# A change to a kernel

A Trainium2 kernel in raw Bass. Each change is traced through the code before it is run; then its result is given, and at the end why.

## The inputs

From the reference program:

~~~python
kernel_name = 'mk_gnn_resnorm_d4_gnn_r32_5db10b'
~~~

The reference program's inputs, by name, type and shape:

~~~text
x: float32 [50000, 64]
src: int32 [50000]
dst: int32 [50000]
edge_attr_2: float32 [50000, 2]
edge_attr_48: float32 [50000, 48]
edge_attr_64: float32 [50000, 64]
edge_weight: float32 [50000]
L0_gnn_W0_1: float32 [64, 64]
L0_gnn_W1_1: float32 [64, 64]
L0_gnn_b1: float32 [64]
L0_gnn_W0_2: float32 [64, 64]
L0_gnn_W1_2: float32 [64, 64]
L0_gnn_b2: float32 [64]
L1_gnn_W1: float32 [48, 64]
L1_gnn_b1: float32 [64]
L1_gnn_W2: float32 [64, 64]
L1_gnn_b2: float32 [64]
L1_gnn_W3: float32 [64, 64]
L1_gnn_b3: float32 [64]
L1_gnn_W4: float32 [64, 64]
L1_gnn_b4: float32 [64]
L2_gnn_W: float32 [64, 64]
L2_gnn_al: float32 [64, 1]
L2_gnn_ar: float32 [64, 1]
L3_gnn_Wq: float32 [3, 64, 64]
L3_gnn_bq: float32 [3, 64]
L3_gnn_Wk: float32 [3, 64, 64]
L3_gnn_bk: float32 [3, 64]
L3_gnn_Wv: float32 [3, 64, 64]
L3_gnn_bv: float32 [3, 64]
L3_gnn_We: float32 [3, 64, 2]
L3_gnn_Wskip: float32 [3, 64, 64]
L3_gnn_bskip: float32 [3, 64]
L3_gnn_gamma: float32 [3, 64]
L3_gnn_beta: float32 [3, 64]
~~~

## The kernel

This version passes the check below. Parts that the changes do not touch are left out, as marked.

~~~python
import concourse.bass as bass
from concourse import mybir
from contextlib import ExitStack, contextmanager
F32 = mybir.dt.float32
I32 = mybir.dt.int32
U32 = mybir.dt.uint32
BF16 = mybir.dt.bfloat16
ALU = mybir.AluOpType
ACT = mybir.ActivationFunctionType
AX = mybir.AxisListType
N = 50000
P = 125
T = N // P
D = 64
W = D + 1
H = 3
F3 = D + 3
# ... lines 18 to 35 left out
def ahead(eng, first, second, nb=NB):
# ... lines 37 to 71 left out
class Chain:
    def __init__(self, eng, sem, per, start=0):
        self.eng, self.sem, self.per, self.start = eng, sem, per, start
    def at(self, b):
# ... lines 76 to 82 left out
class Program:
# ... lines 84 to 87 left out
    def sem(self, ctx, name):
# ... lines 89 to 91 left out
        if nth == len(mine):
            mine.append(self.keep.enter_context(self.nc.semaphore(f"{name}{nth}")))
        return mine[nth]
    def pool_dma_sem(self, name):
        self.count += 1
        return self.keep.enter_context(self.nc.semaphore(f"{name}_{self.count}"))
# ... lines 98 to 108 left out
    def sb(self, ctx, name, shape, dt=F32):
        self.count += 1
        return ctx.enter_context(self.nc.sbuf_tensor(f"{name}_{self.count}", shape, dt))
    def ps(self, ctx, name, shape):
        self.count += 1
        return ctx.enter_context(self.nc.psum_tensor(f"{name}_{self.count}", shape, F32))
# ... lines 115 to 118 left out
def wide(ap, shape):
    return ap.to_broadcast(shape)
def setup(k, keep, span):
    nc, a, sb, sem = k.nc, k.a, k.sb, k.sem
# ... lines 123 to 135 left out
    k.ident = sb(keep, "ident", [P, P])
    k.ones = sb(keep, "ones", [P, P])
    x_all = sb(span, "x_all", [P, T, D])
    with k.stage() as ctx:
# ... lines 140 to 166 left out
        s_x, s_y, s_hv = sem(ctx, "s_x"), sem(ctx, "s_y"), sem(ctx, "s_hv")
# ... lines 168 to 172 left out
        with nc.Block() as block:
            @block.sync
            def _(sp):
# ... lines 176 to 185 left out
                for i in range(XN):
                    sp.wait_ge(s_y, i + 1)
# ... lines 188 to 196 left out
            def _(dve):
# ... lines 198 to 261 left out
                for i in range(XN):
                    q = slice(i * XT, (i + 1) * XT)
                    dve.tensor_tensor(x_all[:, q, :], x_all[:, q, :], wide(k.dinv[:, q].unsqueeze(2), [P, XT, D]), ALU.mult).then_inc(s_y, 1)
# ... lines 265 to 299 left out
class Edges:
# ... lines 301 to 321 left out
    def pool(self, pool, agg):
        k = self.k
        def gather(b, h, r):
# ... lines 325 to 327 left out
            for index, _, _, now in self.gathers:
                pool.tensor_copy(now[:, h, :], cols(index, b)).then_inc(self.s_index, 1)
# ... lines 330 to 406 left out
def filter_edges(k, table):
    nc, a, sb, sem, ps = k.nc, k.a, k.sb, k.sem, k.ps
    HC = HALF * P
    with k.stage() as ctx:
# ... lines 411 to 436 left out
        with nc.Block() as block:
# ... lines 438 to 456 left out
            def _(pe):
                pe.wait_ge(s_w, 8 * 16)
                pe.transpose(pT[0:D, 0, 0:D], w3[:, :], k.ident[0:D, 0:D]).then_inc(s_w34, 1)
# ... lines 460 to 498 left out
            def _(act):
                def body(b, h, r):
# ... lines 501 to 507 left out
                    act.activation(act_in[:, :, :], act_in[:, :, :], ACT.Exp, scale=0.5).then_inc(s_a, 1)
# ... lines 509 to 542 left out
def segment_softmax(k, logits, heads):
    nc, sb, sem = k.nc, k.sb, k.sem
    with k.stage() as ctx:
# ... lines 546 to 553 left out
        with nc.Block() as block:
            @block.vector
            def _(dve):
# ... lines 557 to 559 left out
                for i in range(heads):
# ... lines 561 to 573 left out
                    dve.tensor_tensor(one, one, full[:, :], ALU.subtract).then_inc(s_ready, 1)
# ... lines 575 to 587 left out
    nc, a, sb, sem = k.nc, k.a, k.sb, k.sem
# ... lines 589 to 658 left out
def transformer_logits(k, kept, logits, table):
    nc, a, sb, sem, ps = k.nc, k.a, k.sb, k.sem, k.ps
    HC = HALF * P
    with k.stage() as ctx:
# ... lines 663 to 673 left out
        s_w, s_fold, s_ea, s_v, s_kept, s_T, s_Ts, s_U, s_dot, s_c = (
            sem(ctx, n) for n in ("s_w", "s_fold", "s_ea", "s_v", "s_kept", "s_T", "s_Ts", "s_U", "s_dot", "s_c"))
        with nc.Block() as block:
# ... lines 677 to 700 left out
            def _(pe):
# ... lines 702 to 705 left out
                pe.wait_ge(s_c, 4)
# ... lines 707 to 728 left out
            def _(dve):
                dve.memset(kept[:, :, D + 2:D + 3], 1.0).then_inc(s_c, 1)
                dve.memset(farT[D:D + 1, :, :], 1.0).then_inc(s_c, 1)
                dve.wait_ge(s_ea, 16)
                dve.tensor_copy(kept[:, :, D:D + 2], ea[:, :].rearrange("p (t f) -> p t f", f=2)).then_inc(s_c, 1)
                dve.wait_ge(s_fold, 1)
                dve.tensor_copy(fold[:, :], pU[0:D + 1, 0, 0:W3]).then_inc(s_c, 1)
                dve.wait_ge(s_c, 4)
# ... lines 737 to 750 left out
S = 100
K = 128
TILES = N // S
# ... lines 754 to 760 left out
    sb = k.sb
# ... lines 762 to 773 left out
def windows(k):
    nc, a, sb, sem, ps = k.nc, k.a, k.sb, k.sem, k.ps
    GR = TILES // J
    with k.stage() as ctx:
# ... lines 778 to 808 left out
        at = lambda t, g: bass.IndirectOffsetOnAxis(ap=t[:, g:g + 1].bitcast(U32), axis=0)
        with nc.Block() as block:
            @block.gpsimd
            def _(pool):
# ... lines 813 to 815 left out
                for g in range(GR):
                    pool.indirect_dma_start(row_i[:, g, :], None, a["dst"].rearrange("(p t) -> p t", t=T), at(where_i, g)).then_inc(s_row, 16)
                pool.wait_ge(s_start, 1)
                one = lambda t: t.rearrange("(e o) -> e o", o=1)
                for g in range(GR):
                    for out, src in ((src_i, one(a["src"])), (dst_i, one(a["dst"])), (wgt, one(a["edge_weight"])), (attr, a["edge_attr_2"])):
                        pool.indirect_dma_start(out[:, g, :], None, src, at(start_i, g)).then_inc(s_win, 16)
# ... lines 823 to 829 left out
            def _(pe):
# ... lines 831 to 834 left out
                for g in range(GR):
                    for t in (srcf[:, g, :], dstf[:, g, :], wgt[:, g, :], attr[:, g, :].rearrange("j (e f) -> j f e", f=2)[:, 0, :],
# ... lines 837 to 839 left out
                        pe.transpose(pT[n % 2][:, 0:J], t, k.ident[:, :]).then_inc(s_t, 1)
                        n += 1
                for c in range(T // S):
                    pe.wait_ge(s_tc, n - 1)
                    pe.transpose(pT[n % 2][0:S, 0:P], k.dinv[:, c * S:(c + 1) * S], k.ident[:, :]).then_inc(s_t, 1)
# ... lines 845 to 849 left out
            def _(dve):
# ... lines 851 to 861 left out
                dve.tensor_scalar(diag[:, :], k.ident[:, :], dlast[:, 0:1], None, ALU.mult).then_inc(s_diag, 1)
# ... lines 863 to 904 left out
    def __init__(self, k, ctx, table, width=D):
# ... lines 906 to 925 left out
class Norm:
    def __init__(self, k, ctx, newton=False):
# ... lines 928 to 935 left out
    def first(self, dve, link, r, h):
# ... lines 937 to 958 left out
    def newton_steps(self, pool, h, nth, done):
# ... lines 960 to 966 left out
        for n, step in enumerate(steps):
# ... lines 968 to 970 left out
            pool.wait_ge(self.s_step, done * len(steps) + n + 1)
        pool.sem_inc(self.s_std, 1)
def window_cheb(k, xs, table, w0, w1, bias, outs, skip=None):
    nc, a, sb, sem, ps = k.nc, k.a, k.sb, k.sem, k.ps
    with k.stage() as ctx:
# ... lines 976 to 991 left out
        s_w, s_v, s_xT, s_xTs, s_aTs, s_hot, s_B, s_Bused, s_y, s_one, s_v2, s_leftused = (sem(ctx, n) for n in names)
        s_in = [sem(ctx, "s_in") for _ in range(2)]
        s_left = [sem(ctx, "s_left") for _ in range(2)]
        s_out = [sem(ctx, "s_out") for _ in range(2)]
        with nc.Block() as block:
            @block.sync
            def _(sp):
# ... lines 999 to 1005 left out
                def store(b, h, r):
                    sp.wait_ge(s_y, b + 1)
                    for t, o in zip(y, outs):
                        sp.dma_start(nodes(o, b), t[:, h, :, :]).then_inc(s_out[h], 16)
# ... lines 1010 to 1013 left out
                for h in range(2):
                    sp.wait_ge(s_out[h], 16 * len(outs) * WB // 2)
# ... lines 1016 to 1071 left out
            def _(dve):
# ... lines 1073 to 1082 left out
                def combine(b, h, r):
# ... lines 1084 to 1090 left out
                    if skip is None:
                        if started(r):
                            dve.wait_ge(s_out[h], r * (16 * len(outs)))
                        dve.tensor_scalar(y[0][:, h, :, :], z[:, h, :, :], 0.0, None, ALU.max)
                        c.link(dve.scalar_tensor_tensor(y[1][:, h, :, :], z[:, h, :, :], 0.0, dinv, ALU.max, ALU.mult))
                        dve.sem_inc(s_y, 1)
# ... lines 1097 to 1102 left out
                def finish(b, h, r):
                    c2.at(b)
                    if started(r):
                        dve.wait_ge(s_out[h], r * 16)
                    norm.second(dve, c2.link, z[:, h, :, :], h, y[0][:, h, :, :], b + 1)
                    dve.sem_inc(s_y, 1)
# ... lines 1109 to 1113 left out
def window_filter(k, x, out):
    nc, a, sb, sem, ps = k.nc, k.a, k.sb, k.sem, k.ps
# ... lines 1116 to 1118 left out
    with k.stage() as ctx:
# ... lines 1120 to 1152 left out
        (s_w, s_w34, s_fold, s_we, s_one, s_two, s_v, s_Z, s_E, s_H, s_G, s_soft, s_used, s_msg, s_hot,
         s_Gused, s_rstd, s_y, s_mv, s_out, s_tick, s_low, s_exp, s_ln) = (sem(ctx, n) for n in names)
# ... lines 1155 to 1158 left out
        with nc.Block() as block:
            @block.sync
            def _(sp):
# ... lines 1162 to 1186 left out
                sp.wait_ge(s_out, 16 * WB // 2)
# ... lines 1188 to 1197 left out
            def _(pe):
                pe.wait_ge(s_w, 8 * 16)
                pe.transpose(pZ[0:D, 0, 0:D], w3[:, :], k.ident[0:D, 0:D]).then_inc(s_w34, 1)
# ... lines 1201 to 1241 left out
            def _(act):
# ... lines 1243 to 1248 left out
                def finish(b, h, r):
                    if h == 1:
                        act.wait_ge(s_rstd, r + 1)
                        if started(r):
                            act.wait_ge(s_out, r * 16)
                        for u in range(2 * U):
                            ins = act.activation(y[:, u // U, u % U, :], z[:, u // U, u % U, :], ACT.Identity, bias=shift[:, u:u + 1], scale=rstd[:, u:u + 1])
                        ins.then_inc(s_y, 1)
                        act.wait_ge(s_y, r + 1)
                        act.dma_start(pair(r), y[:, :, :, :].rearrange("i h u d -> i (h u) d")).then_inc(s_out, 16)
                stagger(act, WB, (1, softplus), (-2, finish))
            @block.vector
            def _(dve):
# ... lines 1262 to 1299 left out
                def one_hots(b, h, r):
                    if started(r):
                        dve.wait_ge(s_G, b - 1)
                    dve.tensor_tensor(hot[:, h, :, :], wide(k.iota_s[:, :].unsqueeze(1), [K, U, S]),
                                      wide(k.w_rel[:, bass.ds(b * U, U)].unsqueeze(2), [K, U, S]), ALU.is_equal).then_inc(s_hot, 1)
                def combine(b, h, r):
# ... lines 1306 to 1309 left out
                    if started(r):
                        dve.wait_ge(s_y, r)
# ... lines 1312 to 1339 left out
def attention(k, x, out):
    nc, a, sb, sem, ps = k.nc, k.a, k.sb, k.sem, k.ps
    B = 10
    HB = B // 2
    NBATCH = TILES // B
    GT = 2 * B
    NG = TILES // GT
    RB, XB = 6, 6
    LB = 3
    STEPS = NBATCH + LB + 2
    with k.stage() as ctx:
# ... lines 1351 to 1367 left out
        relp = sb(ctx, "relp", [GT, NG, K])
        cont = sb(ctx, "cont", [GT, NG, K + 1])
        pen = sb(ctx, "pen", [GT, NG, K + 1])
# ... lines 1371 to 1378 left out
        names = ("s_w", "s_load", "s_pen", "s_oh", "s_al", "s_dot", "s_S", "s_T", "s_m", "s_exp", "s_sums", "s_P", "s_Ps", "s_hot", "s_msg", "s_A",
                 "s_aTs", "s_B", "s_Bused", "s_var", "s_rstd", "s_ln", "s_std", "s_y", "s_out", "s_v", "s_used")
        (s_w, s_relp, s_pen, s_hotT, s_er, s_E, s_logit, s_LT, s_shifted, s_exp, s_al, s_alT, s_alpha, s_hot, s_ra, s_A,
         s_aT, s_B, s_z, s_var, s_rstd, s_ln, s_scale, s_y, s_out, s_v, s_el) = (sem(ctx, n) for n in names)
# ... lines 1383 to 1386 left out
        with nc.Block() as block:
            @block.sync
            def _(sp):
# ... lines 1390 to 1404 left out
                sp.wait_ge(s_out, 16 * NG)
# ... lines 1406 to 1415 left out
            def _(pe):
# ... lines 1417 to 1430 left out
                def turn_alpha(g):
                    pe.wait_ge(s_al, g + 1)
                    pe.transpose(pL[:, K:K + GT], al[:, :], k.ident[0:GT, 0:GT]).then_inc(s_alT, 1)
# ... lines 1434 to 1450 left out
                for st in range(STEPS):
                    b = st - LB
# ... lines 1453 to 1462 left out
            def _(act):
                act.preload_act_table_set("natural_log_exp_and_others")
                def exps(g):
                    act.wait_ge(s_shifted, g + 1)
                    act.activation(ex[:, :], ex[:, :], ACT.Exp).then_inc(s_exp, 1)
# ... lines 1468 to 1478 left out
                def root(g):
# ... lines 1480 to 1482 left out
                    act.activation(rstd[:, g % 2, :], rstd[:, g % 2, :], ACT.Exp, scale=-0.5).then_inc(s_rstd, 1)
                def normalise(g):
                    act.wait_ge(s_scale, g + 1)
                    if g:
                        act.wait_ge(s_out, 16 * g)
                    for u in range(GT):
                        ins = act.activation(y[:, u, :], z[:, g % 2, u // B, u % B, :], ACT.Identity, bias=shift[:, g % 2, u:u + 1], scale=rstd[:, g % 2, u:u + 1])
                    ins.then_inc(s_y, 1)
                    act.wait_ge(s_y, g + 1)
                    act.dma_start(tiles(out, g * GT, GT), y[:, :, :]).then_inc(s_out, 16)
                for st in range(STEPS):
                    b = st - LB
                    if b >= 2 and b % 2 == 0:
                        root(b // 2 - 1)
                    if st % 2 == 0 and 2 <= st <= NBATCH:
                        exps(st // 2 - 1)
# ... lines 1499 to 1502 left out
                    if b >= 2 and b % 2 == 0:
                        normalise(b // 2 - 1)
            @block.vector
            def _(dve):
                v = Chain(dve, s_v, 0)
                v.at(0)
                link = v.link
                dve.wait_ge(s_w, 48)
                def node_terms(b):
# ... lines 1512 to 1514 left out
                    link(dve.tensor_tensor(eprod[:, b % 2, :, :], xg[:, b % XB, :, :], wide(war[:, :].unsqueeze(1), [S, B, D]), ALU.mult))
# ... lines 1516 to 1519 left out
                def one_hots(b):
                    if b >= 2:
                        dve.wait_ge(s_A, 2 * b - 2)
                    dve.tensor_tensor(hot[:, b % 2, :, :], wide(k.iota_s[:, :].unsqueeze(1), [K, B, S]),
                                      wide(k.w_rel[:, b * B:(b + 1) * B].unsqueeze(2), [K, B, S]), ALU.is_equal).then_inc(s_hot, 1)
                def edge_terms(b):
                    dve.wait_ge(s_rows[b % RB], 16 * B * (b // RB + 1))
                    link(dve.tensor_tensor(prod[:, b % 2, :, :], rows[:, b % RB, :, :], wide(wal[:, :].unsqueeze(1), [K, B, D]), ALU.mult))
# ... lines 1528 to 1535 left out
                def maxima(g):
# ... lines 1537 to 1540 left out
                    dve.tensor_tensor(ex[:, :], lt, full[:, :], ALU.subtract).then_inc(s_shifted, 1)
# ... lines 1542 to 1549 left out
                def weigh(b):
                    g = b // 2
                    dve.wait_ge(s_alpha, g + 1)
                    if b >= 2:
                        dve.wait_ge(s_A, 2 * b - 2)
                    dve.tensor_tensor(ra[:, b % 2, :, :], rows[:, b % RB, :, :], wide(alpha[:, g % 2, (b % 2) * B:(b % 2 + 1) * B].unsqueeze(2), [K, B, D]), ALU.mult).then_inc(s_ra, 1)
                def combine(b):
                    g = b // 2
                    dve.wait_ge(s_B, b + 1)
                    if g >= 2:
                        dve.wait_ge(s_y, g - 1)
# ... lines 1561 to 1589 left out
                for st in range(STEPS):
                    b = st - LB
                    if 1 <= b <= NBATCH:
                        combine(b - 1)
                    if 0 <= b < NBATCH:
                        weigh(b)
# ... lines 1596 to 1610 left out
def transformer(k, x, out):
    nc, a, sb, sem, ps = k.nc, k.a, k.sb, k.sem, k.ps
    HD = H * D
    Q = 4
    QUADS, PAIRS = TILES // Q, TILES // 2
    GT = 20
    GP, NG = GT // 2, TILES // GT
    UT = 10
# ... lines 1619 to 1625 stand in the diff
        rows = sb(ctx, "rows", [K, RQ, Q, F3])
        rowsT = sb(ctx, "rowsT", [F3, 2, Q, K])
        xg = sb(ctx, "xg", [S, XG, GT, W])
        hotT = sb(ctx, "hotT", [S, 2, UT * K])
        hot = sb(ctx, "hot", [K, 2, UT, S])
        xd = sb(ctx, "xd", [K, 2, 2, W])
        prod = sb(ctx, "prod", [K, 2, 2, H, W])
        logits = sb(ctx, "logits", [K, 2, H, GT])
        alpha = sb(ctx, "alpha", [K, 2, H, GT])
        value = sb(ctx, "value", [K, VP, 2, HD])
# ... lines 1636 to 1638 left out
        cen = sb(ctx, "cen", [S, 2, GT, D])
        sq = sb(ctx, "sq", [S, 2, GT, D])
        mean, ssq, rstd, tmp = (sb(ctx, n, [S, 2, GT]) for n in ("mean", "ssq", "rstd", "tmp"))
        cont = sb(ctx, "cont", [H * GT, NG, K + 1])
        pen = sb(ctx, "pen", [H * GT, NG, K + 1])
        top, full, ex, run, al = (sb(ctx, n, [H * GT, K]) for n in ("top", "full", "ex", "run", "al"))
        wq = sb(ctx, "wq", [D, H, W])
        wk = sb(ctx, "wk", [D, H, F3])
# ... lines 1647 to 1652 stand in the diff
        relp = o[0:H * GT, :, :, :].rearrange("p a b c -> p (a b c)")[:, 0:NG * K].rearrange("p (g e) -> p g e", e=K)
        pR = ps(ctx, "pR", [F3, 512])
        pY = [ps(ctx, "pY", [K, 2, 512]) for _ in range(2)]
        pD = ps(ctx, "pD", [K, 512])
        pO = ps(ctx, "pO", [S, 512])
        pX = ps(ctx, "pX", [K, 512])
        names = ("s_w", "s_one", "s_fold", "s_c", "s_pen", "s_load", "s_attr", "s_R", "s_Rs", "s_oh", "s_hot", "s_dot", "s_U", "s_Z", "s_Vs", "s_ready", "s_S",
                 "s_T", "s_m", "s_exp", "s_al", "s_P", "s_Ps", "s_msg", "s_xT", "s_xTs", "s_O", "s_Oused", "s_v", "s_zc", "s_stack", "s_var", "s_rstd",
                 "s_std", "s_sums", "s_part", "s_leftused", "s_kept", "s_y", "s_out", "s_ln")
        (s_w, s_one, s_fold, s_c, s_pen, s_relp, s_attr, s_R, s_Rs, s_hotT, s_hot, s_D, s_Ds, s_Y, s_value, s_prod, s_L, s_LT, s_shift, s_exp, s_al, s_alT,
         s_alpha, s_vw, s_X, s_Xs, s_O, s_Os, s_v, s_cen, s_sq, s_var, s_rstd, s_norm, s_gam, s_next, s_oused, s_res, s_y, s_out, s_ln) = (sem(ctx, n) for n in names)
        s_rows = [k.pool_dma_sem("s_rows") for _ in range(RQ)]
        s_rel, s_xg = [sem(ctx, "s_rel") for _ in range(2)], [sem(ctx, n) for n in ("s_in", "s_in", "s_left", "s_left")]
        loads = [(late[D:W, i, :], a["L3_gnn_beta"][i, :].unsqueeze(0)) for i in range(H - 1)]
        loads.append((beta[:, :], a["L3_gnn_beta"][H - 1, :].partition_broadcast(S)))
        for i in range(H):
            loads += [(wq[:, i, 0:D], a["L3_gnn_Wq"][i, :, :]), (wq[:, i, D:W], a["L3_gnn_bq"][i, :].unsqueeze(1)),
                      (wk[:, i, 0:D], a["L3_gnn_Wk"][i, :, :]), (wk[:, i, D:D + 2], a["L3_gnn_We"][i, :, :]),
                      (wk[:, i, D + 2:F3], a["L3_gnn_bk"][i, :].unsqueeze(1)),
                      (nat[:, i, 0:D], a["L3_gnn_Wv"][i, :, :]), (nat[:, i, D:D + 2], a["L3_gnn_We"][i, :, :]),
                      (nat[:, i, D + 2:F3], a["L3_gnn_bv"][i, :].unsqueeze(1)),
# ... lines 1674 to 1692 stand in the diff
        def turned_x(st):
            return sum(n_x(i) is not None for i in range(st))
        with nc.Block() as block:
            @block.sync
            def _(sp):
                for t, w in loads:
                    sp.dma_start(t, w).then_inc(s_w, 16)
                for i in range(H):
# ... lines 1701 to 1707 left out
                def load_x(g):
                    if g >= XG:
                        sp.wait_ge(s_res, g - XG + 1)
# ... lines 1711 to 1714 left out
                for st in range(STEPS):
                    if st % GP == 7 and st // GP + 1 < NG:
                        load_x(st // GP + 1)
                    if st % UP == 1 and 1 <= st // UP < NU - 1:
                        load_rel(st // UP + 1)
                sp.wait_ge(s_out, 16 * NG)
            @block.gpsimd
            def _(pool):
# ... lines 1723 to 1731 left out
                def scale_and_add(g, i):
                    c, t = cen[:, g % 2, :, :], sq[:, g % 2, :, :]
                    n = norms.index((g, i)) + 1
                    pool.wait_ge(s_norm, n)
                    pool.tensor_tensor(c, c, wide(gamma[:, i, :].unsqueeze(1), [S, GT, D]), ALU.mult).then_inc(s_gam, 1)
                    pool.wait_ge(s_gam, scaled.index((g, i)) + 1)
                    if i < H - 1:
                        pool.tensor_tensor(t, c, o[:, g % 2, :, (i + 1) * D:(i + 2) * D], ALU.add).then_inc(s_next, 1)
                        if i == H - 2:
                            pool.wait_ge(s_next, scaled.index((g, i)) + 1)
                            pool.sem_inc(s_oused, 1)
                    else:
                        pool.tensor_tensor(c, c, wide(beta[:, :].unsqueeze(1), [S, GT, D]), ALU.add).then_inc(s_next, 1)
                for q in range(RQ):
                    gather(q)
# ... lines 1747 to 1753 stand in the diff
            def _(pe):
# ... lines 1755 to 1765 stand in the diff
                    if q:
                        pe.wait_ge(s_Rs, q)
                    for u in range(Q):
                        ins = pe.transpose(pR[:, u * K:(u + 1) * K], rows[:, q % RQ, u, :], k.ident128[:, :])
                    ins.then_inc(s_R, 1)
                def spread(p):
                    pe.wait_ge(s_hotT, p // UP + 1)
                    pe.wait_ge(s_xg[p // GP % XG], 16 * (p // GP // XG + 1))
                    if p:
                        pe.wait_ge(s_Ds, p)
                    for i in range(2):
                        t = 2 * p + i
                        ins = pe.matmul(pD[:, i * W:(i + 1) * W], hotT[:, p // UP % 2, t % UT * K:(t % UT + 1) * K], xg[:, p // GP % XG, t % GT, :], start=True, stop=True)
                    ins.then_inc(s_D, 1)
                def products(p):
# ... lines 1781 to 1783 left out
                    for i in range(2):
                        t = 2 * p + i
                        ins = pe.matmul(pY[p % 2][:, i, 0:Y3 + HD], rowsT[:, t // Q % 2, t % Q, :], wyv[:, :], start=True, stop=True)
                    ins.then_inc(s_Y, 1)
                def turn_x(q, st):
                    if q:
                        pe.wait_ge(s_Xs, q)
                    if st >= GP:
                        pe.wait_ge(s_shift, min(st // GP, NG))
                    if st >= GP + 2:
                        pe.wait_ge(s_alpha, min((st - 2) // GP, NG))
                    for u in range(Q):
                        t = q * Q + u
                        ins = pe.transpose(pX[0:W, u * S:(u + 1) * S], xg[:, t // GT % XG, t % GT, :], k.ident[0:S, 0:S])
                    ins.then_inc(s_X, 1)
                def sums(p):
# ... lines 1800 to 1802 left out
                    if p:
                        pe.wait_ge(s_Os, p)
                    for i in range(2):
                        t = 2 * p + i
                        pe.matmul(pO[:, i * HD:(i + 1) * HD], hot[:, p // UP % 2, t % UT, :], vw[:, p % 2, i, :], start=True, stop=False)
                        ins = pe.matmul(pO[:, i * HD:(i + 1) * HD], xT[:, t // Q % 2, t % Q, :], ws[:, :], start=False, stop=True)
                    ins.then_inc(s_O, 1)
                def turn_logits(g):
                    pe.wait_ge(s_L, (g + 1) * GP)
                    if g:
                        pe.wait_ge(s_alpha, g)
                    done = turned_x(g * GP + GP)
                    if done:
                        pe.wait_ge(s_Xs, done)
                    pe.transpose(pX[0:H * GT, 0:K], logits[:, g % 2, :, :].rearrange("e i u -> e (i u)"), k.ident128[:, :]).then_inc(s_LT, 1)
                def turn_alpha(g):
                    pe.wait_ge(s_al, g + 1)
                    pe.wait_ge(s_shift, g + 1)
                    done = turned_x(g * GP + GP + 2)
                    if done:
                        pe.wait_ge(s_Xs, done)
                    pe.transpose(pX[:, K:K + H * GT], al[:, :], k.ident[0:H * GT, 0:H * GT]).then_inc(s_alT, 1)
                turn_rows(0)
                for st in range(STEPS):
                    p = st - LB
                    if st % 2 == 0 and st // 2 + 1 < QUADS:
                        turn_rows(st // 2 + 1)
                    if st < PAIRS:
                        spread(st)
                    g, n = divmod(st, GP)
                    if n == 0 and 1 <= g <= NG:
                        turn_logits(g - 1)
                    if n == 2 and 1 <= g <= NG:
                        turn_alpha(g - 1)
                    if 0 <= p < PAIRS:
                        sums(p)
                    if st < PAIRS:
# ... lines 1840 to 1843 left out
            def _(act):
                act.preload_act_table_set("natural_log_exp_and_others")
                act.wait_ge(s_fold, 1)
                act.activation(wyv[:, 0:Y3], pY[0][0:F3, 0, 0:Y3], ACT.Copy)
                act.activation(wyv[:, Y3:Y3 + HD], pY[1][0:F3, 0, 0:HD], ACT.Copy).then_inc(s_c, 1)
# ... lines 1849 to 1858 left out
                def copy_value(p):
# ... lines 1860 to 1862 left out
                    act.activation(value[:, p % VP, :, :], pY[p % 2][:, :, Y3:Y3 + HD], ACT.Copy).then_inc(s_value, 1)
# ... lines 1864 to 1868 left out
                def copy_out(p):
                    act.wait_ge(s_O, p + 1)
                    g, t = p // GP, 2 * p % GT
                    if g >= 2:
                        act.wait_ge(s_oused, g - 1)
                    act.activation(o[:, g % 2, t:t + 2, :].rearrange("i u d -> i (u d)"), pO[:, 0:2 * HD], ACT.Copy).then_inc(s_Os, 1)
                def exps(g):
                    act.wait_ge(s_shift, g + 1)
                    act.activation(ex[:, :], ex[:, :], ACT.Exp, scale=float(D) ** -0.5).then_inc(s_exp, 1)
                def copy_alpha(g):
                    act.wait_ge(s_alT, g + 1)
                    if g >= 2:
# ... lines 1881 to 1889 stand in the diff
                    act.activation(rstd[:, g % 2, :], ssq[:, g % 2, :], ACT.Ln).then_inc(s_ln, 1)
                    act.wait_ge(s_ln, n)
                    act.activation(rstd[:, g % 2, :], rstd[:, g % 2, :], ACT.Exp, scale=-0.5).then_inc(s_rstd, 1)
                def store(g):
                    act.wait_ge(s_y, g + 1)
                    act.dma_start(tiles(out, g * GT, GT), cen[:, g % 2, :, :]).then_inc(s_out, 16)
                copy_rows(0)
                for st in range(STEPS):
                    p = st - LB
                    if st % 2 == 0 and st // 2 + 1 < QUADS:
                        copy_rows(st // 2 + 1)
                    if st < PAIRS:
                        copy_spread(st)
                    g, n = divmod(st, GP)
                    if n == 2 and 1 <= g <= NG:
# ... lines 1905 to 1924 stand in the diff
                dve.wait_ge(s_relp, 16 * H)
                dve.wait_ge(s_pen, 1)
                dve.tensor_tensor(cont[:, :, 1:K], relp[:, :, 1:K], relp[:, :, 0:K - 1], ALU.is_equal).then_inc(s_pen, 1)
                dve.wait_ge(s_pen, 2)
                dve.tensor_scalar(pen[:, :, :], cont[:, :, :], -1.0, BIG, ALU.add, ALU.mult).then_inc(s_pen, 1)
                dve.wait_ge(s_fold, 1)
                dve.wait_ge(s_w, 16 * len(loads))
                dve.tensor_copy(ws[:, :], pO[0:W, 0:HD]).then_inc(s_pen, 1)
                dve.wait_ge(s_pen, 4)
                dve.tensor_tensor(ws[D:W, D:HD], ws[D:W, D:HD], late[D:W, :, :].rearrange("o i d -> o (i d)"), ALU.add).then_inc(s_c, 1)
                v = Chain(dve, s_v, 0)
                v.at(0)
# ... lines 1937 to 1940 left out
                def one_hots(u):
                    if u >= 2:
                        dve.wait_ge(s_O, (u - 1) * UP)
                    dve.tensor_tensor(hot[:, u % 2, :, :], wide(k.iota_s[:, :].unsqueeze(1), [K, UT, S]),
                                      wide(k.w_rel[:, u * UT:(u + 1) * UT].unsqueeze(2), [K, UT, S]), ALU.is_equal).then_inc(s_hot, 1)
                def dots(p):
                    g, t = p // GP, 2 * p % GT
                    dve.wait_ge(s_value, p + 1)
                    dve.wait_ge(s_Ds, p + 1)
                    if g >= 2 and p % GP == 0:
                        dve.wait_ge(s_LT, g - 1)
                    if p >= 2:
                        dve.wait_ge(s_L, p - 1)
                    dve.tensor_tensor(prod[:, p % 2, :, :, :], pY[p % 2][:, :, 0:Y3].rearrange("e u (i d) -> e u i d", i=H),
                                      wide(xd[:, p % 2, :, :].unsqueeze(2), [K, 2, H, W]), ALU.mult).then_inc(s_prod, 1)
                    dve.wait_ge(s_prod, p + 1)
                    dve.tensor_reduce(logits[:, g % 2, :, t:t + 2].rearrange("e i u -> e u i"), prod[:, p % 2, :, :, :], AX.X, ALU.add).then_inc(s_L, 1)
                def maxima(g):
# ... lines 1959 to 1962 left out
                    dve.tensor_tensor(ex[:, :], lt, full[:, :], ALU.subtract).then_inc(s_shift, 1)
# ... lines 1964 to 1970 left out
                    dve.tensor_tensor(al[:, :], ex[:, :], top[:, :], ALU.mult).then_inc(s_al, 1)
                def weigh(p):
                    g, t = p // GP, 2 * p % GT
                    dve.wait_ge(s_alpha, g + 1)
                    dve.wait_ge(s_value, p + 1)
                    if p >= 2:
                        dve.wait_ge(s_O, p - 1)
                    for i in range(2):
# ... lines 1979 to 2005 stand in the diff
                    b = g % 2
                    v_, r, t = ssq[:, b, :], rstd[:, b, :], tmp[:, b, :]
                    dve.wait_ge(s_rstd, summed.index((g, i)) + 1)
                    link(dve.tensor_tensor(t, r, r, ALU.mult))
# ... lines 2010 to 2017 stand in the diff
                    if st % UP == 2 and st // UP + 1 < NU:
# ... lines 2019 to 2039 stand in the diff
    link(dve.tensor_scalar(mean, mean, 1.0 / D, None, ALU.mult))
    link(dve.tensor_tensor(r, r, wide(mean.unsqueeze(2), [P, G, D]), ALU.subtract))
    link(dve.tensor_tensor(tmp, r, r, ALU.mult))
    link(dve.tensor_reduce(var, tmp, AX.X, ALU.add))
    link(dve.tensor_scalar(var, var, 1.0 / D, eps, ALU.mult, ALU.add))
    dve.sem_inc(s_var, 1)
    dve.wait_ge(s_std, nth)
    link(dve.reciprocal(var, var))
    link(dve.tensor_tensor(out, r, wide(var.unsqueeze(2), [P, G, D]), ALU.mult))
def node_pass(k, kind, xs, agg_used, weights, bias, outs, skip=None):
    nc, a, sb, sem, ps = k.nc, k.a, k.sb, k.sem, k.ps
# ... lines 2051 to 2053 left out
    with k.stage() as ctx:
# ... lines 2055 to 2066 left out
        pO = ps(ctx, "pO", [P, G * D])
        s_w, s_v, s_f, s_T, s_Ts, s_O, s_var, s_std, s_y, s_stack, s_a = (
            sem(ctx, n) for n in ("s_w", "s_v", "s_f", "s_T", "s_Ts", "s_O", "s_var", "s_std", "s_y", "s_stack", "s_a"))
        s_in = [sem(ctx, "s_in") for _ in range(2)]
        s_out = [sem(ctx, "s_out") for _ in range(2)]
        n_in = 1 + (xs is not None) + (skip is not None)
        n_w = len(weights) + (bias is not None) + (kind == "filter")
        with nc.Block() as block:
            @block.sync
            def _(sp):
# ... lines 2077 to 2088 left out
                def store(b, h, r):
                    sp.wait_ge(s_y, b + 1)
                    for t, o in zip(y, outs):
                        sp.dma_start(rows(o[0], b, o[1]), t[:, h, :, :]).then_inc(s_out[h], 16)
                ahead(sp, load, store)
                for h in range(2):
                    sp.wait_ge(s_out[h], 16 * len(outs) * NB // 2)
            if product:
                @block.tensor
                def _(pe):
                    pe.wait_ge(s_w, 16 * n_w)
                    def transposes(b, h, r):
# ... lines 2101 to 2104 left out
                        for u in range(G):
                            ins = pe.transpose(pT[:, u // HALF, (u % HALF) * P:(u % HALF + 1) * P], stack[:, h, u, :], k.ident[:, :])
                        ins.then_inc(s_T, 1)
                    def products(b, h, r):
# ... lines 2109 to 2112 left out
                        for u in range(G):
                            last = bias is None
                            ins = pe.matmul(pO[:, u * D:(u + 1) * D], stackT[:, u // HALF, (u % HALF) * P:(u % HALF + 1) * P], w[:, :], start=True, stop=last)
                            if not last:
                                ins = pe.matmul(pO[:, u * D:(u + 1) * D], k.ones[0:1, :], brow[:, :], start=False, stop=True)
# ... lines 2118 to 2135 left out
            def _(dve):
                first = Chain(dve, s_f, {"attend": 3, "filter": 1}.get(kind, 1))
                c = Chain(dve, s_v, {"cheb1": 2, "cheb2": 9, "filter": 11, "attend": 9}[kind])
                dve.wait_ge(s_w, 16 * n_w)
                def stacking(b, h, r):
                    first.at(b)
                    dve.wait_ge(s_in[h], r * (16 * n_in) + 16 * n_in)
                    if kind == "filter":
                        first.link(dve.tensor_tensor(left[:, h, :, :], left[:, h, :, :], agg[:, h, :, 0:D], ALU.add))
                    elif kind == "attend":
                        den = stat[:, 2, :]
                        first.link(dve.tensor_scalar(den, agg[:, h, :, D], 1e-30, None, ALU.max))
                        first.link(dve.reciprocal(den, den))
                        first.link(dve.tensor_tensor(stack[:, h, :, :], agg[:, h, :, 0:D], wide(den.unsqueeze(2), [P, G, D]), ALU.mult))
                    else:
                        first.link(dve.scalar_tensor_tensor(stack[:, h, :, D:2 * D], agg[:, h, :, 0:D], -1.0, wide(cols(k.dinv, b).unsqueeze(2), [P, G, D]), ALU.mult, ALU.mult))
                    first.end()
                    dve.sem_inc(s_stack, 1)
                def rest(b, h, r):
                    c.at(b)
                    po = pO[:, :].rearrange("p (u d) -> p u d", d=D)
                    if product:
                        dve.wait_ge(s_O, b + 1)
                    if started(r):
                        dve.wait_ge(s_out[h], r * (16 * len(outs)))
                    if kind == "cheb1":
                        c.link(dve.tensor_scalar(y[0][:, h, :, :], po, 0.0, None, ALU.max))
                        dve.sem_inc(s_a, 1)
                        c.link(dve.tensor_tensor(y[1][:, h, :, :], y[0][:, h, :, :], wide(cols(k.dinv, b).unsqueeze(2), [P, G, D]), ALU.mult))
                    elif kind == "filter":
                        norm_steps(k, dve, c.link, left[:, h, :, :], tmp[:, :, :], stat, s_var, s_std, b + 1, y[0][:, h, :, :])
                        c.link(dve.tensor_tensor(tmp[:, :, :], y[0][:, h, :, :], wide(arow[:, :].unsqueeze(1), [P, G, D]), ALU.mult))
# ... lines 2168 to 2173 left out
                    dve.sem_inc(s_y, 1)
                    c.end()
                ahead(dve, stacking, rest)
def transformer_nodes(k, x, agg3, out):
    nc, a, sb, sem, ps = k.nc, k.a, k.sb, k.sem, k.ps
    HC = HALF * P
    with k.stage() as ctx:
        agg = sb(ctx, "agg", [P, 2, G, H, F3])
        xin = sb(ctx, "xin", [P, 2, G, W])
        aggT = sb(ctx, "aggT", [F3, H, P])
        aggT2 = sb(ctx, "aggT2", [F3, H, P])
        xT = sb(ctx, "xT", [W, P])
        xT2 = sb(ctx, "xT2", [W, P])
        nat = sb(ctx, "nat", [D, H, F3 + W])
        wv = sb(ctx, "wv", [F3, H, D])
# ... lines 2189 to 2197 left out
        pT = [ps(ctx, "pT", [F3, 512]) for _ in range(2)]
        pO = [ps(ctx, "pO", [P, 512]) for _ in range(2)]
        names = ("s_w", "s_wT", "s_wc", "s_v", "s_f", "s_T", "s_Ts", "s_O", "s_Oc", "s_var", "s_std", "s_y", "s_stack", "s_one", "s_part", "s_o3")
        s_w, s_wT, s_wc, s_v, s_f, s_T, s_Ts, s_O, s_Oc, s_var, s_std, s_y, s_stack, s_one, s_part, s_o3 = (sem(ctx, n) for n in names)
        s_in = [sem(ctx, "s_in") for _ in range(2)]
        s_out = [sem(ctx, "s_out") for _ in range(2)]
        aT, xTs = [aggT, aggT2], [xT, xT2]
        with nc.Block() as block:
            @block.sync
            def _(sp):
                for i in range(H):
                    for t, src in ((nat[:, i, 0:D], a["L3_gnn_Wv"][i, :, :]), (nat[:, i, D:D + 2], a["L3_gnn_We"][i, :, :]),
                                   (nat[:, i, D + 2:F3], a["L3_gnn_bv"][i, :].unsqueeze(1)),
                                   (nat[:, i, F3:F3 + D], a["L3_gnn_Wskip"][i, :, :]), (nat[:, i, F3 + D:F3 + W], a["L3_gnn_bskip"][i, :].unsqueeze(1)),
# ... lines 2212 to 2217 left out
                def store(b, h, r):
                    sp.wait_ge(s_y, b + 1)
                    sp.dma_start(rows(out, b, D), y[:, h, :, :]).then_inc(s_out[h], 16)
                ahead(sp, load, store)
                for h in range(2):
                    sp.wait_ge(s_out[h], 16 * NB // 2)
            @block.tensor
            def _(pe):
                pe.wait_ge(s_w, 16 * 7 * H)
                for i in range(H):
                    if i:
                        pe.wait_ge(s_wc, 2 * i)
                    pe.transpose(pT[0][0:F3, 0:D], nat[:, i, 0:F3], k.ident[0:D, 0:D])
                    pe.transpose(pT[1][0:W, 0:D], nat[:, i, F3:F3 + W], k.ident[0:D, 0:D]).then_inc(s_wT, 1)
                pe.wait_ge(s_wc, 2 * H)
                def body(b, h, r):
                    pe.wait_ge(s_stack, b + 1)
                    def turn(u):
# ... lines 2236 to 2239 left out
                        for j in range(H):
                            pe.transpose(pT[i][:, j * P:(j + 1) * P], agg[:, h, u, j, :], k.ident[:, :])
                        pe.transpose(pT[i][0:W, H * P:H * P + P], xin[:, h, u, :], k.ident[:, :]).then_inc(s_T, 1)
                    def product(u):
# ... lines 2244 to 2248 left out
                        pe.matmul(pO[i][:, 0:H * D], xTs[i][:, :], ws[:, :], start=True, stop=False, skip_group_check=True)
                        for j in range(H):
                            ins = pe.matmul(pO[i][:, j * D:(j + 1) * D], aT[i][:, j, :], wv[:, j, :], start=False, stop=True, skip_group_check=True)
# ... lines 2252 to 2259 left out
            def _(act):
                for i in range(H):
                    act.wait_ge(s_wT, i + 1)
                    act.activation(wv[:, i, :], pT[0][0:F3, 0:D], ACT.Copy).then_inc(s_wc, 1)
                    act.activation(ws[:, i * D:(i + 1) * D], pT[1][0:W, 0:D], ACT.Copy).then_inc(s_wc, 1)
                def body(b, h, r):
                    for u in range(G + 1):
# ... lines 2267 to 2275 left out
                        if u:
# ... lines 2277 to 2280 left out
                            act.activation(o3[:, u - 1, :], pO[i][:, 0:H * D], ACT.Copy).then_inc(s_Oc, 1)
# ... lines 2282 to 2286 left out
            def _(dve):
                first = Chain(dve, s_f, 3)
# ... lines 2289 to 2291 left out
                def stacking(b, h, r):
                    first.at(b)
                    dve.wait_ge(s_in[h], r * 32 + 32)
                    first.link(dve.tensor_scalar(den[:, :, :], agg[:, h, :, :, F3 - 1], 1e-30, None, ALU.max))
                    first.link(dve.reciprocal(den[:, :, :], den[:, :, :]))
                    first.link(dve.tensor_tensor(agg[:, h, :, :, :], agg[:, h, :, :, :], wide(den[:, :, :].unsqueeze(3), [P, G, H, F3]), ALU.mult))
                    first.end()
                    dve.sem_inc(s_stack, 1)
                def rest(b, h, r):
# ... lines 2301 to 2313 left out
                    if started(r):
                        dve.wait_ge(s_out[h], r * 16)
                    norm_steps(k, dve, c.link, s, tmp[:, :, :], stat, s_var, s_std, b * (H + 1) + H + 1, y[:, h, :, :])
                    dve.sem_inc(s_y, 1)
# ... lines 2318 to 2325 left out
        k.scaled = table("scaled", D)
# ... lines 2327 to 2384 left out
~~~

## The check

Each version is built for the chip and then run in the instruction-level simulator with its race detector on. The run must end, and the outputs must be finite and agree with the reference within bounds. A version can fail by a data race, a semaphore race, a deadlock, NaN or inf, wrong values, a read of memory that it has not written, or a refusal by the build. The simulator fills memory that was never written with NaN and refuses most reads of bytes that still belong to an earlier tile.

## Change 1, to the kernel above

~~~diff
--- before.py
+++ after.py
@@ -1619,7 +1619,7 @@
     UP, NU = UT // 2, TILES // UT
     RQ, VP, XG = 3, 16, 4
     LB = 14
-    CHAIN = LB + GP
+    CHAIN = LB + GP + 1
     Y3 = H * W
     STEPS = PAIRS + LB + 20
     with k.stage() as ctx:
@@ -1647,6 +1647,7 @@
         nat = sb(ctx, "nat", [D, H, F3 + W])
         wyv = sb(ctx, "wyv", [F3, Y3 + HD])
         ws = sb(ctx, "ws", [W, HD])
+        centring = sb(ctx, "centring", [D, D])
         late = sb(ctx, "late", [W, H - 1, D])
         gamma = sb(ctx, "gamma", [S, H, D])
         beta = sb(ctx, "beta", [S, D])
@@ -1674,19 +1675,13 @@
                       (nat[:, i, F3:F3 + D], a["L3_gnn_Wskip"][i, :, :]), (nat[:, i, F3 + D:F3 + W], a["L3_gnn_bskip"][i, :].unsqueeze(1)),
                       (gamma[:, i, :], a["L3_gnn_gamma"][i, :].partition_broadcast(S))]
         tiles = lambda dram, t, n: dram.rearrange("(j i) d -> i j d", i=S)[:, t:t + n, 0:D]
-        def norm_at(st, first):
-            g, n = divmod(st - CHAIN - first, GP)
-            found = []
-            for back in range(2):
-                if 0 <= g - back < NG:
-                    i, rest = divmod(n + back * GP, 4)
-                    if rest == 0 and i < H + 1:
-                        found.append((g - back, i))
-            return found
-        centred = [x_ for st in range(STEPS) for x_ in norm_at(st, 0)]
-        summed = [x_ for st in range(STEPS) for x_ in norm_at(st, 1)]
-        norms = [x_ for st in range(STEPS) for x_ in norm_at(st, 2) if x_[1] < H]
-        scaled = [x_ for st in range(STEPS) for x_ in norm_at(st, 3) if x_[1] < H]
+        PIECES = {"mean": {1: 3, 2: 9, 3: 14}, "centre": {1: 4, 2: 10, 3: 16}, "square": {0: -1, 1: 4, 2: 10, 3: 16},
+                  "variance": {0: 0, 1: 6, 2: 11, 3: 17}, "scale": {0: 1, 1: 7, 2: 12, 3: 18}}
+        def due(what, st):
+            return [(g, i) for i, at in PIECES[what].items() for g, rest in [divmod(st - CHAIN - at, GP)] if rest == 0 and 0 <= g < NG]
+        centred, squared, summed, normed = ([x_ for st in range(STEPS) for x_ in due(what, st)] for what in ("centre", "square", "variance", "scale"))
+        norms = [x_ for x_ in normed if x_[1] < H]
+        scaled = norms
         def n_x(st):
             q, odd = divmod(st - LB + 1, 2)
             return q if not odd and 0 <= q < QUADS else None
@@ -1747,7 +1742,7 @@
                 for st in range(STEPS):
                     if st % 2 == 0 and st // 2 + RQ < QUADS:
                         gather(st // 2 + RQ)
-                    for g, i in norm_at(st, 3):
+                    for g, i in due("scale", st):
                         if i < H:
                             scale_and_add(g, i)
             @block.tensor
@@ -1755,11 +1750,16 @@
                 pe.wait_ge(s_w, 16 * len(loads))
                 for i in range(H):
                     pe.matmul(pY[0][0:F3, 0, i * W:(i + 1) * W], wk[:, i, :], wq[:, i, :], start=True, stop=True)
-                    pe.transpose(pY[1][0:F3, 0, i * D:(i + 1) * D], nat[:, i, 0:F3], k.ident[0:D, 0:D])
-                    ins = pe.transpose(pO[0:W, i * D:(i + 1) * D], nat[:, i, F3:F3 + W], k.ident[0:D, 0:D])
+                    if i:
+                        pe.transpose(pY[1][0:F3, 0, i * D:(i + 1) * D], nat[:, i, 0:F3], k.ident[0:D, 0:D])
+                        ins = pe.transpose(pO[0:W, i * D:(i + 1) * D], nat[:, i, F3:F3 + W], k.ident[0:D, 0:D])
+                    else:
+                        pe.wait_ge(s_c, 1)
+                        pe.matmul(pY[1][0:F3, 0, 0:D], nat[:, 0, 0:F3], centring[:, :], start=True, stop=True)
+                        pe.matmul(pO[0:W, 0:D], nat[:, 0, F3:F3 + W], centring[:, :], start=True, stop=True)
                 ins.then_inc(s_fold, 1)
                 pe.wait_ge(s_one, 2)
-                pe.wait_ge(s_c, 2)
+                pe.wait_ge(s_c, 3)
                 def turn_rows(q):
                     pe.wait_ge(s_rows[q % RQ], 16 * Q * (q // RQ + 1))
                     pe.wait_ge(s_attr, q + 1)
@@ -1881,9 +1881,16 @@
                         act.wait_ge(s_vw, (g - 1) * GP)
                     act.activation(alpha[:, g % 2, :, :].rearrange("e i u -> e (i u)"), pX[:, K:K + H * GT], ACT.Copy).then_inc(s_alpha, 1)
                 def square(g, i):
-                    n = centred.index((g, i)) + 1
-                    act.wait_ge(s_cen, n)
-                    act.activation(sq[:, g % 2, :, :], cen[:, g % 2, :, :], ACT.Square).then_inc(s_sq, 1)
+                    if i:
+                        act.wait_ge(s_cen, centred.index((g, i)) + 1)
+                        cur = cen[:, g % 2, :, :]
+                    else:
+                        act.wait_ge(s_Os, (g + 1) * GP)
+                        if g >= 2:
+                            act.wait_ge(s_res, g - 1)
+                            act.wait_ge(s_y, g - 1)
+                        cur = o[:, g % 2, :, 0:D]
+                    act.activation(sq[:, g % 2, :, :], cur, ACT.Square).then_inc(s_sq, 1)
                 def root(g, i):
                     n = summed.index((g, i)) + 1
                     act.wait_ge(s_var, n)
@@ -1905,20 +1912,21 @@
                         copy_alpha(g - 1)
                     if 0 <= p < PAIRS:
                         copy_out(p)
+                    if n == 0 and 1 <= g <= NG:
+                        exps(g - 1)
                     if st < PAIRS:
                         copy_value(st)
                     if n_x(st) is not None:
                         copy_x(n_x(st))
-                    if n == 0 and 1 <= g <= NG:
-                        exps(g - 1)
-                    for c, i in norm_at(st, 0):
+                    for c, i in due("square", st):
                         square(c, i)
-                    for c, i in norm_at(st, 1):
+                    for c, i in due("variance", st):
                         root(c, i)
-                    if (st - CHAIN) % GP == 5 and 0 <= (st - CHAIN - 15) // GP < NG and st >= CHAIN + 15:
-                        store((st - CHAIN - 15) // GP)
+                    if (st - CHAIN) % GP == 9 and 0 <= (st - CHAIN - 19) // GP < NG:
+                        store((st - CHAIN - 19) // GP)
             @block.vector
             def _(dve):
+                dve.tensor_scalar(centring[:, :], k.ident[0:D, 0:D], 1.0 / D, None, ALU.subtract).then_inc(s_c, 1)
                 dve.memset(rows[:, :, :, D + 2:F3], 1.0).then_inc(s_one, 1)
                 dve.memset(xg[:, :, :, D:W], 1.0).then_inc(s_one, 1)
                 dve.memset(cont[:, :, :], 0.0).then_inc(s_pen, 1)
@@ -1979,27 +1987,21 @@
                         ins = dve.tensor_tensor(vw[:, p % 2, i, :].rearrange("e (i d) -> e i d", i=H), value[:, p % VP, i, :].rearrange("e (i d) -> e i d", i=H),
                                                 wide(alpha[:, g % 2, :, t + i].unsqueeze(2), [K, H, D]), ALU.mult)
                     ins.then_inc(s_vw, 1)
-                def centre(g, i):
+                def means(g, i):
                     b = g % 2
-                    if i == 0:
-                        dve.wait_ge(s_Os, (g + 1) * GP)
-                        if g >= 2:
-                            dve.wait_ge(s_out, 16 * (g - 1))
-                        cur = o[:, b, :, 0:D]
-                    else:
-                        cur = sq[:, b, :, :]
-                    if 0 < i < H:
-                        dve.wait_ge(s_next, scaled.index((g, i - 1)) + 1)
+                    cur = sq[:, b, :, :]
+                    dve.wait_ge(s_next, scaled.index((g, i - 1)) + 1)
                     if i == H:
-                        dve.wait_ge(s_next, scaled.index((g, i - 1)) + 1)
                         link(dve.scalar_tensor_tensor(cur, cen[:, b, :, :], 0.0, xg[:, g % XG, :, 0:D], ALU.max, ALU.add))
                         dve.sem_inc(s_res, 1)
                     link(dve.tensor_reduce(mean[:, b, :], cur, AX.X, ALU.add))
                     link(dve.tensor_scalar(mean[:, b, :], mean[:, b, :], 1.0 / D, None, ALU.mult))
-                    dve.tensor_tensor(cen[:, b, :, :], cur, wide(mean[:, b, :].unsqueeze(2), [S, GT, D]), ALU.subtract).then_inc(s_cen, 1)
+                def centre(g, i):
+                    b = g % 2
+                    dve.tensor_tensor(cen[:, b, :, :], sq[:, b, :, :], wide(mean[:, b, :].unsqueeze(2), [S, GT, D]), ALU.subtract).then_inc(s_cen, 1)
                 def variance(g, i):
                     b = g % 2
-                    dve.wait_ge(s_sq, centred.index((g, i)) + 1)
+                    dve.wait_ge(s_sq, squared.index((g, i)) + 1)
                     link(dve.tensor_reduce(ssq[:, b, :], sq[:, b, :, :], AX.X, ALU.add))
                     dve.tensor_scalar(ssq[:, b, :], ssq[:, b, :], 1.0 / D, EPS, ALU.mult, ALU.add).then_inc(s_var, 1)
                 def normalise(g, i):
@@ -2010,8 +2012,11 @@
                     link(dve.tensor_tensor(t, t, v_, ALU.mult))
                     link(dve.tensor_scalar(t, t, -0.5, 1.5, ALU.mult, ALU.add))
                     link(dve.tensor_tensor(r, r, t, ALU.mult))
+                    if i == 0 and g >= 2:
+                        dve.wait_ge(s_out, 16 * (g - 1))
+                    cur = cen[:, b, :, :] if i else o[:, b, :, 0:D]
                     done = s_norm if i < H else s_y
-                    dve.tensor_tensor(cen[:, b, :, :], cen[:, b, :, :], wide(r.unsqueeze(2), [S, GT, D]), ALU.mult).then_inc(done, 1)
+                    dve.tensor_tensor(cen[:, b, :, :], cur, wide(r.unsqueeze(2), [S, GT, D]), ALU.mult).then_inc(done, 1)
                 one_hots_T(0)
                 for st in range(STEPS):
                     p = st - LB
@@ -2019,21 +2024,23 @@
                         one_hots_T(st // UP + 1)
                     if st % UP == 3 and 0 <= (st - LB + 1) // UP + 1 < NU and st >= LB - UP - 1:
                         one_hots((st - LB + 1) // UP + 1)
-                    if 0 <= p + 1 < PAIRS:
-                        weigh(p + 1)
-                    if st < PAIRS:
-                        dots(st)
                     g, n = divmod(st, GP)
                     if n == 0 and 1 <= g <= NG:
                         maxima(g - 1)
-                    if n == 1 and 1 <= g <= NG:
+                    if 0 <= p + 1 < PAIRS:
+                        weigh(p + 1)
+                    for c, i in due("scale", st):
+                        normalise(c, i)
+                    if st < PAIRS:
+                        dots(st)
+                    if n == 0 and 1 <= g <= NG:
                         weights(g - 1)
-                    for c, i in norm_at(st, 0):
+                    for c, i in due("mean", st):
+                        means(c, i)
+                    for c, i in due("centre", st):
                         centre(c, i)
-                    for c, i in norm_at(st, 1):
+                    for c, i in due("variance", st):
                         variance(c, i)
-                    for c, i in norm_at(st, 2):
-                        normalise(c, i)
 def norm_steps(k, dve, link, r, tmp, stat, s_var, s_std, nth, out, eps=EPS):
     mean, var = stat[:, 0, :], stat[:, 1, :]
     link(dve.tensor_reduce(mean, r, AX.X, ALU.add))
~~~

### Trace

1. Hunks in order.
 - Constants: `CHAIN = LB + GP + 1`; `STEPS = PAIRS + LB + 20` unchanged.
 - New SBUF tile `centring` [64, 64].
 - `norm_at` replaced by `PIECES` and `due`; new lists `squared`, `normed`; `scaled = norms`.
 - Pool: `scale_and_add` now runs at "scale" steps.
 - PE set-up: head 0 uses matmuls against `centring` into `pY[1]` and `pO`; waits on `s_c` at 1 and 3.
 - ACT: `square` for i = 0 reads `o`; `exps` moved up; `store` step changed.
 - DVE: `centring` written first; `centre` split into `means` and `centre`; `normalise` takes `o` for i = 0 and the `s_out` wait; loop order changed.

2. Numbers. TILES = 50000/100 = 500, PAIRS = 250, QUADS = 125, GT = 20, GP = 10, NG = 25, LB = 14. CHAIN = 14 + 10 + 1 = 25. STEPS = 250 + 14 + 20 = 284, so `st` runs 0..283. The old CHAIN was 24.

3. Is the set-up fold correct? `tensor_scalar(centring, ident, 1/D, None, subtract)` gives I − 1/64, which is symmetric. `nat[:, 0, 0:F3]` is [64, 67], so the matmul leaves [67, 64]: the transpose with each row's mean removed. The `pO` product is [65, 64]. Both operands start at partition 0 in SBUF, output goes to PSUM in fp32. Head 0's columns of `wyv` and `ws` are thus centred, bias rows included. `late` is added only to columns `D:HD`, so head 0's aggregated `o[..., 0:D]` has zero mean and its mean square is its variance. The algebra holds.

4. Can a start flag in a shared bank destroy the other heads? The Trainium skill's PSUM page says a first matmul clears bits, not data, over the bank; each group here is one instruction on disjoint columns, so nothing accumulates. `ins` at the end is the i = 2 transpose, and that page has matmuls completing in program order, so `s_fold` covers the two plain matmuls.

5. Can different increments meet `pe.wait_ge(s_c, 1)`? The printed increments are the `centring` write, ACT's second `wyv` copy and DVE's `ws` add. The last two come behind `wait_ge(s_fold, 1)`, and `s_fold` comes after this wait. Only `centring` can supply the 1. The later total is 3, which matches `pe.wait_ge(s_c, 3)`. `k.ident` was filled in an earlier stage.

6. Do the counted lists agree with issue order? Residues modulo 10: square 9, 4, 0, 6; variance 0, 6, 1, 7; scale 1, 7, 2, 8; mean 3, 9, 4; centre 4, 0, 6. No two items of one kind share a step, and each engine walks the same `due`, so the indices match.

7. First trip, g = 0: `square` at st 24, where ACT has already copied pair 10, so `s_Os >= 10` is met by its own earlier work. `variance` and `root` at 25, `normalise` at 26, Pool scale at 26, `means` at 28, `centre` and `square` at 29, variance 31, scale 32. Then mean 34, centre 35, variance 36, scale 37, mean 39, centre 41, variance 42, scale 43. Each consumer stands at or after its producer.

8. Does the removed `s_out` wait leave `cen` open? Its first writer is now `normalise(g, 0)`, and there `dve.wait_ge(s_out, 16 * (g - 1))` stands just before the write. For g = 2 it needs `store(0)`; ACT issues that at st 44, DVE waits at st 46. No cycle.

9. Can ACT's early `square(g, 0)` overwrite `sq` in use? It waits `s_y, g - 1`: the final normalise of g − 2, after variance read that `sq`. For g = 2 that is st 43, before ACT's 44. `o` is reused only after `s_oused`, from Pool's i = 1 add, which follows `normalise(g, 0)` through `s_norm`. For group g that release is issued at st 12 + 10g, ahead of `copy_out` at 14 + 10g.

10. Does moving `maxima`, `exps` and `weights` make a cycle at st = 10g? `maxima` needs `turn_logits`, which needs `s_L` up to 10g, counted by dots of st ≤ 10g − 1. `exps` follows `maxima`; ACT's preceding `copy_out` needs `sums`, whose `weigh` ran a step earlier. `weights` follows `dots(10g)`, fed by `copy_value(10g)` just after `exps`. No cycle in the printed lines; part of `maxima` and `weights` is left out.

11. Does the last group finish? `variance(24, 3)` is at 25 + 17 + 240 = 282 and scale at 283, the last step, so DVE does give `s_y` = 25. The store line is `if (st - CHAIN) % GP == 9 and 0 <= (st - CHAIN - 19) // GP < NG`. `store(0)` is at st 44; middle trip `store(12)` at 164; `store(23)` at 274. `store(24)` needs st = 25 + 19 + 240 = 284. The loop stops at 283, where (283 − 25) % 10 = 8.

12. Is there another store behind the loop? In the printed text the ACT body ends with that `if`, and `@block.vector` follows. Formerly the last store stood at 24 + 15 + 240 = 279, inside the range. Now 24 stores are issued, `s_out` ends at 384, and SP's `sp.wait_ge(s_out, 16 * NG)` asks for 400. `store` holds the only printed increment of `s_out` in this stage. SP waits for ever, and the last 20 tiles are never written.

13. Other waits on `s_out`: `normalise(24, 0)` needs 16 × 23 = 368, met by `store(22)` at st 264 before DVE's st 266, so the stop comes only at SP's last wait.

14. Weighing: the fold, lists and buffer reuse close on printed lines. The missing last store is certain on every schedule, and nothing found fails before it. The forecast is a hang at the sync engine's final wait.

Verdict before the run: it deadlocks (chance of passing: 4 in 100).

### Result

The version deadlocked.

~~~text
DeadlockException: Deadlock detected!
simulate(): machine quiescent with 5 timeline(s) still parked — deadlock:
  Core 0: SP waits for an instruction of its own.
  The program has branches, so an instruction said to be still to come may never run.
  Core 0: SP is stuck at I-36737 (UnconditionalBranch, just after kernel.py:1702): s_out0 (Sem148) is 384 and must be >= 400. SP I-37590 (DMACopy, kernel.py:2099) would add 16, but comes 86 instructions after this wait, on the same engine; 20 more instructions would add to it.
  Core 0: PL is stuck at I-36751 (EventSemaphore, just after kernel.py:1739): barrier_Pool_Activation_PE_DVE_SP_gather (Sem96) is 3 and must be >= 4. SP I-36748 (Drain, just before kernel.py:108) would add 1, but comes 1 instruction after I-36737, where SP is stuck; 124 more instructions would add to it.
  Core 0: ACT is stuck at I-36743 (EventSemaphore, just after kernel.py:1899): barrier_Pool_Activation_PE_DVE_SP_release (Sem97) is 0 and must be >= 1. PL I-36752 (EventSemaphore) would add 4, but comes 1 instruction after I-36751, where PL is stuck; 31 more instructions would add to it.
  Core 0: PE is stuck at I-36745 (EventSemaphore, just after kernel.py:1808): barrier_Pool_Activation_PE_DVE_SP_release (Sem97) is 0 and must be >= 1. PL I-36752 (EventSemaphore) would add 4, but comes 1 instruction after I-36751, where PL is stuck; 31 more instructions would add to it.
  ... the rest is left out
~~~

## Trying a fix

Step 11 found the fault and step 12 its effect. `s_out0` at 384 is 24 stores of 16, and SP's 400 is `16 * NG`; Pool, ACT and PE stand parked at the block's barrier behind SP. The repair must supply step 284, so `STEPS` grows by one and every other place keeps its order.

~~~diff
--- before.py
+++ after.py
@@ -1622,5 +1622,5 @@
     CHAIN = LB + GP + 1
     Y3 = H * W
-    STEPS = PAIRS + LB + 20
+    STEPS = PAIRS + LB + 21
     with k.stage() as ctx:
         rows = sb(ctx, "rows", [K, RQ, Q, F3])
~~~

With `STEPS` at 285, step 284 gives (284 - 25) % 10 = 9 and group 24, so `store(24)` is issued after `s_y` reached 25 at step 283, and `s_out` ends at 400. The printed bounds on `PAIRS`, `QUADS`, `NU` and `NG` give the added step no other work, and the lists gain no item. The first run reached the final wait; wrong values or a fault behind that wait could still have been hidden. Chance of passing: 88 in 100.

The patched version passed the check.

The run confirms the cause: with one more step the last store is issued and SP's wait is met, with no second fault shown behind it; the patched version was not run on a chip. This is a cure. It adds no wait and gives up no part of the change; it adds one more pass to each `STEPS` loop. Storing one step earlier, in the step of the last `normalise`, is another place the code shows, not run.

## Why change 1 failed

The rule is the code's arithmetic: the loop bound must exceed the step of the last group's last piece. Before the change, the same `STEPS` left room behind the last store. A chip would be harmed as well (not run): the wait cannot be met, which the Trainium skill's page on hangs lists as a cause, and the last 20 output tiles are never stored.

The trace in hindsight. The forecast was right. Steps 11 and 12 decided it, and both hold. The result fits step 13: SP is stopped by its final wait. Step 10 rested partly on left-out lines of `maxima` and `weights`, as it said. Step 5 counted only printed increments of `s_c`, and the filling of `k.ident` that it places in an earlier stage is not printed. The failing run reached the final wait, which leaves no earlier hang in steps 5 or 10. The patched version passed, so the fold, the lists and the buffer reuse of steps 3 to 9 stand in the check as well.

To carry over. When a change moves the offsets of a software pipeline or its loop bound, compute the step of the last group's last piece, here the store, and compare it with the loop bound and with the total that the final wait expects.
